# A change to a kernel

A Trainium2 kernel in raw Bass. Each change is traced through the code before it is run; then its result is given, and at the end why.

## The inputs

From the reference program:

~~~python
kernel_name = 'mk_adaln_d2_jaxref_r8_d8a1b7'
~~~

The reference program's inputs, by name, type and shape:

~~~text
L0_attn_x: float32 [2, 1024, 128]
L0_attn_Wq: float32 [128, 128]
L0_attn_bq: float32 [128]
L0_attn_Wk: float32 [128, 128]
L0_attn_bk: float32 [128]
L0_attn_Wv: float32 [128, 128]
L0_attn_bv: float32 [128]
L0_attn_Wo: float32 [128, 128]
L0_attn_bo: float32 [128]
L0_attn_alpha: float32 []
L0_ffn_ln1_w: float32 [128]
L0_ffn_ln1_b: float32 [128]
L0_ffn_ln2_w: float32 [128]
L0_ffn_ln2_b: float32 [128]
L0_ffn_smha_sim: float32 [128, 8]
L0_ffn_smha_gates: float32 [8]
L0_ffn_q_proj: float32 [8, 128, 128]
L0_ffn_k_proj: float32 [8, 128, 128]
L0_ffn_v_proj: float32 [8, 128, 128]
L0_ffn_o_proj: float32 [8, 128, 128]
L0_ffn_moe_sim: float32 [128, 8]
L0_ffn_moe_gates: float32 [8]
L0_ffn_w1: float32 [8, 128, 128]
L0_ffn_w2: float32 [8, 128, 128]
L0_c: float32 [2, 128]
L0_wmod: float32 [128, 768]
L1_attn_W_in: float32 [128, 512]
L1_attn_W_conv: float32 [256, 1, 4]
L1_attn_b_conv: float32 [256]
L1_attn_W_x: float32 [256, 33]
L1_attn_W_dt: float32 [1, 256]
L1_attn_b_dt: float32 [256]
L1_attn_W_out: float32 [256, 128]
L1_attn_A_log: float32 [256, 16]
L1_attn_D: float32 [256]
L1_ffn_gate_w: float32 [8, 128]
L1_ffn_gate_bias: float32 [8]
L1_ffn_Wu: float32 [8, 512, 128]
L1_ffn_bu: float32 [8, 512]
L1_ffn_Wd: float32 [8, 128, 512]
L1_ffn_bd: float32 [8, 128]
L1_ffn_sWu: float32 [512, 128]
L1_ffn_sbu: float32 [512]
L1_ffn_sWd: float32 [128, 512]
L1_ffn_sbd: float32 [128]
L1_c: float32 [2, 128]
L1_wmod: float32 [128, 768]
~~~

## The kernel

This version passes the check below. Parts that the changes do not touch are left out, as marked.

~~~python
from collections import namedtuple
from contextlib import ExitStack
import numpy as np
import concourse.bass as bass
from concourse import mybir
F32 = mybir.dt.float32
BF16 = mybir.dt.bfloat16
ALU = mybir.AluOpType
ACT = mybir.ActivationFunctionType
AX = mybir.AxisListType
P = 128
B, T, D = 2, 1024, 128
N = B * T
SUP = 512
NSUP = N // SUP
SUPB = T // SUP
NBLK = N // P
BLKS = SUP // P
NH, HD = 16, 8
HG = 4
NG = NH // HG
QB = T // P
E = 8
DI, DS, KC = 256, 16, 4
HALVES = DI // P
F = 512
# ... lines 27 to 35 stand in the diff
    for name, width in parts:
        out[name] = (at, width)
        at += width
# ... lines 39 to 52 left out
def semaphores(sem, prefix, names):
    return namedtuple("Semaphores", names)(*[sem(prefix + name) for name in names])
class Steps:
    def __init__(self, sem):
        self.sem, self.count = sem, 0
    def on(self, engine):
        def step(ins):
            self.count += 1
            ins.then_inc(self.sem, 1)
            engine.wait_ge(self.sem, self.count)
# ... lines 63 to 71 stand in the diff
        def sb(name, shape, dt=F32):
            return ctx.enter_context(nc.sbuf_tensor(name, shape, dt))
        def sem(name):
            return ctx.enter_context(nc.semaphore(name))
        m = Shared()
        m.nc, m.sem, m.out = nc, sem, out
        m.xC = sb("xC", [P, N])
        m.att = sb("att_tile", [P, ATT_W])
        m.ffn = sb("ffn_tile", [P, FFN_W])
        m.late = sb("late", [P, L1_W])
        m.row = sb("row", [P, ROW_W])
# ... lines 83 to 89 stand in the diff
        m.gate = sb("gate", [P, 2 * 6 * B])
        m.small = sb("small", [P, 64])
# ... lines 92 to 108 stand in the diff
            at, w = ATT_COLS[name]
            return m.att[:, at:at + w]
        def f(name):
            at, w = FFN_COLS[name]
            return m.ffn[:, at:at + w]
        def l(name):
            at, w = L1_COLS[name]
            return m.late[:, at:at + w]
        def r(name):
            at, w = ROW_COLS[name]
            return m.row[:, at:at + w]
# ... lines 120 to 123 left out
        hC = ar[:, 0:N]
# ... lines 125 to 131 left out
def load_and_constants(m):
# ... lines 133 to 136 left out
    with nc.Block() as block:
# ... lines 138 to 145 left out
        def _(pool):
# ... lines 147 to 154 left out
            (nc.gpsimd.iota(decay[:, :], pattern=[[1, 2 * T - P]], base=-(T - P), channel_multiplier=-1,
                                allow_small_or_imprecise_dtypes=True)).then_inc(lag_ready, 1)
            nc.gpsimd.affine_select(out=m.ident[:, :], in_=m.ident[:, :], compare_op=ALU.not_equal, fill=1.0,
                                    base=0, pattern=[[-1, P]], channel_multiplier=1)
            nc.gpsimd.affine_select(out=m.causal[:, :], in_=m.causal[:, :], compare_op=ALU.is_ge, fill=NEG,
                                    base=0, pattern=[[-1, P]], channel_multiplier=1)
            for part in range(NPART):
# ... lines 162 to 169 stand in the diff
            nc.vector.tensor_scalar(m.small[:, 0:1], m.r("alpha"), -1.0, None, ALU.mult).then_inc(negalpha, 1)
        @block.scalar
        def _(act):
# ... lines 173 to 179 left out
def modulation(m):
    nc = m.nc
    silu_ready, mod_summed = m.sem("silu_ready"), m.sem("mod_summed")
# ... lines 183 to 185 left out
    with nc.Block() as block:
# ... lines 187 to 190 left out
        def _(pe):
            pe.wait_ge(silu_ready, 1)
            for layer in range(2):
                w = m.a(f"wmod{layer}")
                for j in range(6):
                    at = (layer * 6 + j) * B
                    mm = nc.tensor.matmul(ps[:, at:at + B], w[:, j * D:(j + 1) * D],
                                          silu_c[:, layer * B:(layer + 1) * B], start=True, stop=True)
            mm.then_inc(mod_summed, 1)
# ... lines 200 to 206 stand in the diff
            step(nc.vector.scalar_tensor_tensor(out=m.gate[:, :], in0=m.mod[:, :], scalar=-1.0, in1=m.mod[:, :],
                                                op0=ALU.mult, op1=ALU.max))
            step(nc.vector.tensor_scalar(m.gate[:, :], m.gate[:, :], 0.25, None, ALU.max))
# ... lines 210 to 214 left out
        at = (layer * 6 + j) * B + b
# ... lines 216 to 218 left out
    m.gated = lambda layer, j, s: column(m.gate, layer, j, s // SUPB)
def layer_norm(m, src, dst, scale, bias, tmp):
    nc, ln = m.nc, m.ln
    call = m.ln_calls
# ... lines 223 to 229 left out
    std = m.small[:, 8:8 + NBLK]
    rstd = m.small[:, 24:24 + NBLK]
    raw = lambda s: m.bank[s // 2][:, (s % 2) * SUP:(s % 2 + 1) * SUP]
    back = lambda s: m.bank[2 + s // 2][:, (s % 2) * SUP:(s % 2 + 1) * SUP]
    with nc.Block() as block:
# ... lines 235 to 272 left out
        def _(act):
            for s in range(NSUP):
                k0 = s * BLKS
                act.wait_ge(ln.var, c4 + s + 1)
                nc.scalar.activation(std[:, k0:k0 + BLKS], mv[:, k0:k0 + BLKS, 1], ACT.Sqrt,
                                     bias=m.eps[:, 0:1]).then_inc(ln.std, 1)
# ... lines 279 to 281 left out
def attention_tiles(m):
    ar = m.arena
    t = Shared()
    at = 0
    def take(width):
        nonlocal at
        at += width
        return ar[:, at - width:at]
    t.kpad = take(2 * HG * T // 2).bitcast(BF16).rearrange("p (u h k) -> p u h k", u=2, h=HG)
    t.qpair = take(2 * 2 * T // 2).bitcast(BF16).rearrange("p (u h q) -> p u h q", u=2, h=2)
    t.weighted = take(4 * T).rearrange("p (u k) -> p u k", u=4)
# ... lines 293 to 297 left out
    t.raw = m.late[:, 0:B * NG * QB * P].rearrange("p (n q) -> p n q", q=P)
    return t
def head_projections(m, hC):
    nc, t = m.nc, attention_tiles(m)
# ... lines 302 to 314 stand in the diff
    with nc.Block() as block:
        @block.tensor
        def _(pe):
            for s in range(NSUP):
# ... lines 319 to 321 left out
                nc.tensor.matmul(half(m.bank[0], s), m.a("wq"), sup(hC, s), start=True, stop=True).then_inc(s_q, 1)
                nc.tensor.matmul(half(m.bank[1], s), m.a("wk"), sup(hC, s), start=True, stop=True).then_inc(s_k, 1)
# ... lines 324 to 329 left out
        def _(act):
            for s in range(NSUP):
# ... lines 332 to 338 left out
                nc.scalar.activation(sup(parts[1][0], s), half(m.bank[1], s), ACT.Identity,
                                     bias=m.a("bk")).then_inc(s_qk_free, 1)
                for i in range(2):
                    act.wait_ge(s_rest, 2 * s + i + 1)
                    nc.scalar.activation(sup(parts[i][1], s), sup(rest[i], s), ACT.Copy).then_inc(s_second, 1)
        @block.vector
        def _(dve):
            for s in range(NSUP):
                for i in range(2):
                    dve.wait_ge(s_qk_free, 2 * s + i + 1)
                    nc.vector.tensor_tensor(sup(rest[i], s), sup(full[i], s), sup(parts[i][0], s),
                                            ALU.subtract).then_inc(s_rest, 1)
                dve.wait_ge(s_v, s + 1)
                nc.vector.tensor_copy(
                    t.vaug[:, s * BLKS:(s + 1) * BLKS, :, 0:HD].rearrange("p k h c -> p (k h) c"),
                    half(m.bank[2], s).rearrange("p (k c) -> p k c", c=HD)).then_inc(s_v_free, 1)
                for i in range(2):
                    dve.wait_ge(s_second, 2 * s + i + 1)
                    nc.vector.tensor_tensor(sup(parts[i][2], s), sup(rest[i], s), sup(parts[i][1], s),
# ... lines 358 to 370 stand in the diff
             "raw_saved", "v_early", "v_late", "group_loaded", "tiles_zeroed")
    z = semaphores(m.sem, "att_", names)
    negm = m.small[:, 8:16]
    rowmax = m.small[:, 16:24]
    score = [m.bank[0], m.bank[1]]
    turnA, turnB = m.bank[2][:, 0:SUP], m.bank[2][:, SUP:2 * SUP]
# ... lines 377 to 382 stand in the diff
            steps(g)
        steps(GROUPS - 1)
    with nc.Block() as block:
        @block.sync
# ... lines 387 to 403 stand in the diff
            nc.gpsimd.memset(t.kpad[0:STACK, :, 1:HG:2, :], 0.0).then_inc(z.tiles_zeroed, 1)
            pool.wait_ge(z.tiles_zeroed, 1)
            nc.gpsimd.memset(t.kpad[STACK:P, :, 0:HG:2, :], 0.0).then_inc(z.tiles_zeroed, 1)
# ... lines 407 to 412 stand in the diff
                    n = QB * g + i
                    for u in range(HG):
                        k = HG * n + u
                        if i == 0 and u == 2:
                            after(pool, z.pv_done, n - 1)
                            apart(pool)
                            nc.gpsimd.tensor_copy(t.vstat[:, 0, :, :, 0:HD + 1], vg).then_inc(z.v_early, 1)
                        if i == 2 and u == 2:
                            after(pool, z.pv_done, n - 2)
                            apart(pool)
                            nc.gpsimd.tensor_copy(t.vstat[:, 1, :, :, 0:HD + 1], vg).then_inc(z.v_late, 1)
# ... lines 424 to 427 left out
                        nc.gpsimd.tensor_scalar(negm[:, slot:slot + 1], rowmax[:, slot:slot + 1], -1.0, None,
                                                ALU.mult).then_inc(z.negmax, 1)
            every_group(pool, steps)
        @block.tensor
        def _(pe):
# ... lines 433 to 439 stand in the diff
                                          t.qpair[:, g & 1, u // 2, i * P:(i + 1) * P],
                                          t.kpad[:, g & 1, u, h * SUP:(h + 1) * SUP], start=True, stop=True)
                mm.then_inc(z.scored, 1)
            def turn(g, i, u):
                k = HG * (QB * g + i) + u
                after(pe, z.exped, k + 1)
                for turned, bank, copied, k0 in ((z.turnedA, turnA, z.copiedA, 0), (z.turnedB, turnB, z.copiedB, KB)):
# ... lines 447 to 450 left out
                    mm.then_inc(turned, 1)
# ... lines 452 to 467 left out
            def steps(g):
                first, last = type(g) is int and g == 0, type(g) is int and g == GROUPS - 1
# ... lines 470 to 557 left out
def after(engine, sem, count):
    if type(count) is not int:
        engine.wait_ge(sem, count)
    elif count > 0:
        engine.wait_ge(sem, count)
def attention_output(m):
# ... lines 564 to 567 left out
    on = m.arena[:, 64:64 + 4 * D].rearrange("p (u c) -> p u c", u=4)
# ... lines 569 to 572 left out
    with nc.Block() as block:
# ... lines 574 to 602 left out
        def _(dve):
            for k in range(NBLK):
                raw = raw_bank(k).rearrange("p (h c) -> p h c", c=32)
# ... lines 606 to 610 left out
                nc.vector.tensor_tensor(on[:, k % 4, :].rearrange("p (h c) -> p h c", c=HD), raw[:, :, 0:HD],
                                        rec[:, k % 2, :].unsqueeze(2).broadcast_to([P, NH, HD]), ALU.mult).then_inc(z.normed, 1)
            for s in range(NSUP):
                xs = m.xC[:, s * SUP:(s + 1) * SUP]
                dve.wait_ge(z.wo_biased, s + 1)
                nc.vector.scalar_tensor_tensor(out=xs, in0=yC[:, s % 2, :], scalar=m.gated(0, 2, s), in1=xs,
                                               op0=ALU.mult, op1=ALU.add).then_inc(z.x_added, 1)
        @block.scalar
        def _(act):
            for s in range(NSUP):
                act.wait_ge(z.turned_back, BLKS * (s + 1))
                nc.scalar.activation(oC[:, s * SUP:(s + 1) * SUP], half(m.bank[1], s), ACT.Identity,
                                     bias=m.a("bv")).then_inc(z.biased, 1)
                act.wait_ge(z.wo_summed, s + 1)
                if s >= 2:
# ... lines 626 to 668 stand in the diff
    m.gt_calls += 1
    at = 0
    def take(width):
        nonlocal at
# ... lines 673 to 743 stand in the diff
    def take(width):
        nonlocal at
        at += width
        return ar[:, at - width:at]
    m.nC, m.hC, m.qT, m.kT, m.vS, m.aC = (take(N) for _ in range(6))
    tmp = ar[:, at:ar.shape[1]]
# ... lines 750 to 768 left out
def routed_projections(m, tmp):
# ... lines 770 to 776 left out
    PAIRS = NSUP // 2
# ... lines 778 to 847 left out
    mx, nm, l, rl = (col[:, 2 * i:2 * i + 2] for i in range(4))
    scale = float(D) ** -0.5
    score = lambda n: m.bank[n % 2]
    turn = m.bank[2]
    out = lambda n: m.bank[3][:, (n % 2) * SUP:(n % 2) * SUP + P]
    halves_of = lambda w: [(a, min(a + SUP, w)) for a in range(0, w, SUP)]
# ... lines 854 to 951 left out
    PAIRS = NSUP // 2
# ... lines 953 to 1000 left out
    PAIRS = NSUP // 2
# ... lines 1002 to 1057 left out
def mixer(m):
    nc, ar, fr = m.nc, m.arena, m.ffn
    PAD = 4
    W = PAD + T
    at = 0
    def take(width):
        nonlocal at
        at += width
        return ar[:, at - width:at]
# ... lines 1067 to 1069 left out
    t.hP = take(B * W).rearrange("p (b t) -> p b t", b=B)
    t.xs, t.sz, t.dt, t.u = (halves(take(HALVES * N)) for _ in range(4))
    t.dA = take(HALVES * T).rearrange("p (h t) -> p h t", h=HALVES)
    t.g = take(2 * HALVES * T).rearrange("p (u h t) -> p u h t", u=2, h=HALVES)
# ... lines 1074 to 1080 stand in the diff
    t.tmp = 2 * N
    mixer_constants(m, t)
    layer_norm(m, m.xC, lambda s: t.hP[:, s // SUPB, PAD + (s % SUPB) * SUP:PAD + (s % SUPB + 1) * SUP],
               lambda s: m.scale1(1, 1, s), lambda s: m.shift(1, 0, s), tmp=t.tmp + 4096)
# ... lines 1085 to 1088 left out
def mixer_constants(m, t):
    nc = m.nc
    exped = m.sem("a_exped")
# ... lines 1092 to 1103 stand in the diff
            nc.scalar.activation(t.A, m.l("a_log"), ACT.Exp).then_inc(exped, 1)
        @block.vector
        def _(dve):
# ... lines 1107 to 1117 left out
def mixer_input(m, t):
# ... lines 1119 to 1121 left out
    with nc.Block() as block:
# ... lines 1123 to 1139 left out
        def _(act):
            prime(act, z.freed)
            nc.scalar.preload_act_table(ACT.Silu)
            with act.Fori(0, B) as b:
                for par in range(SUPB):
                    s = b * SUPB + par
                    for h in range(HALVES):
                        act.wait_ge(z.x_done, HALVES * s + h + 1)
                        apart(act)
                        nc.scalar.activation(t.xs[:, h, bass.ds(s * SUP, SUP)], ps(h, par), ACT.Silu,
                                             bias=m.l("b_conv")[:, h:h + 1]).then_inc(z.freed, 1)
# ... lines 1151 to 1155 left out
def mixer_steps(m, t):
# ... lines 1157 to 1161 left out
    low = t.scratch[0:2 * DS, 2048:2048 + 2048]
    rest, part2, part3 = low[:, 0:SUP], low[:, SUP:SUP + SUP // 2].bitcast(BF16), low[:, 2 * SUP:2 * SUP + SUP // 2].bitcast(BF16)
    R = 2 * DS
    sup = lambda tile, s: tile[:, s * SUP:(s + 1) * SUP]
    with nc.Block() as block:
# ... lines 1167 to 1208 left out
        def _(act):
            nc.scalar.preload_act_table_set("natural_log_exp_and_others")
            for s in range(NSUP):
# ... lines 1212 to 1219 left out
                nc.scalar.activation(v[:, par], v[:, par], ACT.Ln, bias=m.ones[:, 0:1]).then_inc(z.logged, 1)
                act.wait_ge(z.second, 2 * s + 2)
                nc.scalar.activation(sup(t.stack[R:2 * R], s), part2, ACT.Copy).then_inc(z.third, 1)
                nc.scalar.activation(sup(t.stack[2 * R:3 * R], s), part3, ACT.Copy).then_inc(z.third, 1)
def selective_scan(m, t):
    nc = m.nc
    names = ("b_spread", "c_spread", "b_used", "c_saved", "decayed", "scanned", "weighted", "y_added", "driven",
             "y_gated")
    z = semaphores(m.sem, "ss_", names)
    psB, psC = m.bank[0], m.bank[1]
# ... lines 1230 to 1274 stand in the diff
                    for par in range(2):
# ... lines 1276 to 1321 stand in the diff
    z = semaphores(m.sem, "mo_", ("summed", "added"))
    with nc.Block() as block:
        @block.tensor
# ... lines 1325 to 1337 left out
def experts(m):
    ar = m.arena
    m.hC = ar[:, 0:N]
    layer_norm(m, m.xC, lambda s: m.hC[:, s * SUP:(s + 1) * SUP], lambda s: m.scale1(1, 4, s), lambda s: m.shift(1, 3, s),
               tmp=N)
    top_two_gating(m, ar[:, N:ar.shape[1]])
    expert_sums(m, ar[:, N:ar.shape[1]])
def top_two_gating(m, tmp):
    nc, g = m.nc, m.gt
    call = m.gt_calls
    m.gt_calls += 1
    m.rwTf = m.ffn[0:NPART * E, 0:N]
    KE = NBLK * E
    at = 0
    def take(width):
# ... lines 1353 to 1390 stand in the diff
    z = semaphores(m.sem, "ex_", names)
    XB = 4
    CH = (E + 1) * FC
# ... lines 1394 to 1405 left out
    PAIRS = NSUP // 2
    with nc.Block() as block:
        @block.tensor
        def _(pe):
            prime(pe, z.used)
            with pe.Fori(0, PAIRS) as p2:
                for par in range(2):
                    s = 2 * p2 + par
                    base = CH * s
# ... lines 1415 to 1502 left out
    row = {"alpha": g["L0_attn_alpha"].reshape(1), "smha_gates": g["L0_ffn_smha_gates"], "moe_gates": g["L0_ffn_moe_gates"],
           "gate_bias": g["L1_ffn_gate_bias"], "w_conv": g["L1_attn_W_conv"][:, 0, :].T.reshape(-1)}
# ... lines 1505 to 1518 left out
~~~

## The check

Each version is built for the chip and then run in the instruction-level simulator with its race detector on. The run must end, and the outputs must be finite and agree with the reference within bounds. A version can fail by a data race, a semaphore race, a deadlock, NaN or inf, wrong values, a read of memory that it has not written, or a refusal by the build. The simulator fills memory that was never written with NaN and refuses most reads of bytes that still belong to an earlier tile. The race detector takes semaphore waits and drains, with what follows from them, as order. Queue order serves between TensorE's matmuls and transposes, except in the row-tile case below; on another engine it does not order a compute instruction's write after an earlier compute instruction's read, whatever the distance. It also counts as data races, when nothing orders them, two engines on one PSUM bank and 32-partition quadrant, reads included; two matmuls from different row tiles of one tiling mode into one bank and quadrant; and two Pool instructions in which different Q7 cores both read or both write the same 16 partitions, the cores being counted from each operand's start partition. A wait on an engine's compute instruction covers its earlier compute instructions. Most reads of SBUF or PSUM bytes last written under another tensor's name are refused, padding included.

## Change 1, to the kernel above

~~~diff
--- before.py
+++ after.py
@@ -27,9 +27,10 @@
 FC = F // P
 EPS = 1e-5
 NEG = -3.0e38
+TILE = 32
 NPART = 3
-TERMS = [(0, 0), (0, 1), (1, 0), (0, 2), (2, 0), (1, 1), (1, 2), (2, 1)]
-STACK = len(TERMS) * HD
+TERMS = NPART * NPART - 1
+STACK = TERMS * HD
 PRIMED = 1
 def columns(parts):
     at, out = 0, {}
@@ -63,9 +64,9 @@
         return step
 def apart(engine):
     engine.nop(nofuse=True)
-def prime(engine, *sems):
+def prime(engine, *sems, count=PRIMED):
     for sem in sems:
-        engine.nop(nofuse=True).then_inc(sem, PRIMED)
+        engine.nop(nofuse=True).then_inc(sem, count)
 def build(nc, att_in, ffn_in, l1_in, row_in, x_in, out):
     ctx = ExitStack()
     with ctx:
@@ -83,7 +84,9 @@
         m.ident = sb("ident", [P, P])
         m.ones = sb("ones", [P, P])
         m.causal = sb("causal", [P, P])
-        m.tri = sb("tri", [P, E * E])
+        m.ident16 = sb("ident16", [P, P], BF16)
+        m.countdown = sb("countdown", [P, E])
+        m.one_at_e = sb("one_at_e", [P, TILE])
         m.sel_e = sb("sel_e", [NPART * E, E, P], BF16)
         m.mod = sb("mod", [P, 2 * 6 * B])
         m.gsign = sb("gsign", [P, 2 * 6 * B])
@@ -92,17 +95,17 @@
         m.eps = m.small[:, 2:3]
         m.rowg = sb("rowg", [P, 2 * E])
         m.rwT = sb("rwT", [NPART * E, N], BF16)
-        m.arena = sb("arena", [P, 27600])
+        m.sel_n = sb("sel_n", [NPART * 2 * DS, 2 * DS, P], BF16)
+        m.arena = sb("arena", [P, 25552])
         m.bank = [ctx.enter_context(nc.psum_tensor(f"bank{i}", [P, 2 * SUP], F32)) for i in range(4)]
-        m.stackq = nc.dram_tensor("stackq", [NH, STACK, N], BF16).ap()
-        m.stackk = nc.dram_tensor("stackk", [NH, STACK, N], BF16).ap()
+        m.qk_parts = nc.dram_tensor("qk_parts", [2, NPART, D, N], BF16).ap()
         m.att_in, m.ffn_in, m.l1_in, m.row_in, m.x_in = att_in, ffn_in, l1_in, row_in, x_in
         m.dve = Steps(sem("dve_step"))
         m.act = Steps(sem("act_step"))
         m.pool = Steps(sem("pool_step"))
         m.att_loaded, m.ffn_loaded, m.l1_loaded = sem("att_loaded"), sem("ffn_loaded"), sem("l1_loaded")
         m.ln = semaphores(sem, "ln_", ("raw_T", "var", "std", "norm", "out_T"))
-        m.gt = semaphores(sem, "gate_", ("sq", "simsq", "simstd", "sim", "logits", "norms", "act_out", "act_in", "split",
+        m.gt = semaphores(sem, "gate_", ("sq", "simsq", "simstd", "sim", "logits", "saved", "turned", "act_out", "act_in", "split",
                                         "splitT"))
         m.ln_calls = m.gt_calls = 0
         def a(name):
@@ -162,8 +165,11 @@
                 step(nc.gpsimd.affine_select(out=m.sel_e[:, :, :], in_=m.sel_e[:, :, :], compare_op=ALU.not_equal,
                                              fill=1.0, base=-part * E, pattern=[[-1, E], [0, P]],
                                              channel_multiplier=1))
-            step(nc.gpsimd.iota(m.tri[:, :], pattern=[[1, E], [-1, E]], base=0, channel_multiplier=0,
-                                allow_small_or_imprecise_dtypes=True))
+            nc.gpsimd.iota(m.countdown[:, :], pattern=[[-1, E]], base=E, channel_multiplier=0,
+                           allow_small_or_imprecise_dtypes=True)
+            step(nc.gpsimd.memset(m.one_at_e[:, :], 0.0))
+            nc.gpsimd.memset(m.one_at_e[:, E:E + 1], 1.0)
+            step(nc.gpsimd.tensor_copy(m.ident16[:, :], m.ident[:, :]))
         @block.vector
         def _(dve):
             dve.wait_ge(m.att_loaded, 48)
@@ -200,7 +206,6 @@
         @block.vector
         def _(dve):
             step = m.dve.on(dve)
-            nc.vector.tensor_scalar(m.tri[:, :], m.tri[:, :], 0.0, None, ALU.is_gt)
             dve.wait_ge(mod_summed, 1)
             step(nc.vector.tensor_copy(m.mod[:, :], ps[:, 0:W]))
             step(nc.vector.tensor_scalar(m.gsign[:, :], m.mod[:, :], 0.0, 2.0, ALU.is_ge, ALU.mult))
@@ -302,13 +307,13 @@
     s_q, s_k, s_v = m.sem("q_summed"), m.sem("k_summed"), m.sem("v_summed")
     s_first, s_second, s_third = m.sem("part1_ready"), m.sem("part2_ready"), m.sem("part3_ready")
     s_rest, s_qk_free, s_v_free = m.sem("rest_ready"), m.sem("qk_free"), m.sem("v_free")
-    stored = m.sem("parts_stored")
-    m.stacked = stored
+    m.parts_stored = [m.sem(f"parts_stored{b}") for b in range(B)]
     base = N
     full = [m.arena[:, base + i * N:base + (i + 1) * N] for i in range(2)]
     rest = [m.arena[:, base + (2 + i) * N:base + (3 + i) * N] for i in range(2)]
-    parts = [[m.arena[:, base + 4 * N + (i * NPART + j) * N // 2:base + 4 * N + (i * NPART + j + 1) * N // 2].bitcast(BF16)
-              for j in range(NPART)] for i in range(2)]
+    all_parts = m.arena[:, base + 4 * N:base + 4 * N + 2 * NPART * N // 2].bitcast(BF16).rearrange(
+        "p (i a t) -> p i a t", i=2, a=NPART)
+    parts = [[all_parts[:, i, j, :] for j in range(NPART)] for i in range(2)]
     assert base + 4 * N + 2 * NPART * N // 2 <= m.arena.shape[1] - (2 * T - P) - NBLK * NH * (HD + 1)
     sup = lambda tile, s: tile[:, s * SUP:(s + 1) * SUP]
     half = lambda tile, s: tile[:, (s % 2) * SUP:(s % 2 + 1) * SUP]
@@ -358,13 +363,11 @@
                                             ALU.subtract).then_inc(s_third, 1)
         @block.sync
         def _(sp):
-            for b in range(B):
-                sp.wait_ge(s_third, 2 * SUPB * (b + 1))
-                for row, pair in enumerate(TERMS):
-                    for i, stack in enumerate((m.stackq, m.stackk)):
-                        sp.dma_start(stack[:, row * HD:(row + 1) * HD, b * T:(b + 1) * T],
-                                     parts[i][pair[i]][:, b * T:(b + 1) * T]).then_inc(stored, 16)
-            sp.wait_ge(stored, 2 * B * len(TERMS) * 16)
+            for s in range(NSUP):
+                sp.wait_ge(s_third, 2 * (s + 1))
+                for i in range(2):
+                    sp.dma_start(m.qk_parts[i].rearrange("a d t -> d a t")[:, :, s * SUP:(s + 1) * SUP],
+                                 all_parts[:, i, :, s * SUP:(s + 1) * SUP]).then_inc(m.parts_stored[s // SUPB], 16)
 def decayed_attention(m):
     nc, t = m.nc, attention_tiles(m)
     names = ("scored", "weighted", "negmax", "exped", "turnedA", "turnedB", "copiedA", "copiedB", "pv_done",
@@ -377,6 +380,7 @@
     pv = [m.bank[3][:, 0:P], m.bank[3][:, SUP:SUP + P]]
     KB = QB // 2
     GROUPS = B * NG
+    LOADED = 16 * HG * 2 * NPART
     def every_group(engine, steps):
         steps(0)
         with engine.Fori(1, GROUPS - 1) as g:
@@ -387,17 +391,22 @@
         def _(sp):
             def load(g):
                 b, hg, u = g // NG, g % NG, g % 2
-                qsrc = m.stackq[:, :, b * T:(b + 1) * T].rearrange("(g j w) r k -> g (w r) j k", g=NG, w=2)
-                sp.dma_start(t.qpair[:, u], qsrc[hg]).then_inc(z.group_loaded, 16)
-                ksrc = m.stackk[:, :, b * T:(b + 1) * T].rearrange("(g j w) r k -> g w r j k", g=NG, w=2)
-                for w in range(2):
-                    sp.dma_start(t.kpad[w * STACK:(w + 1) * STACK, u, w:HG:2, :], ksrc[hg, w]).then_inc(z.group_loaded, 16)
+                for head in range(HG):
+                    j, w = head // 2, head % 2
+                    for i, tile in enumerate((t.qpair[:, u, j, :], t.kpad[:, u, head, :])):
+                        src = m.qk_parts[i][:, :, b * T:(b + 1) * T].rearrange("a (h d) t -> h a d t", d=HD)[hg * HG + head]
+                        for a in range(NPART):
+                            n = NPART if a < NPART - 1 else NPART - 1
+                            at = w * STACK + a * NPART * HD
+                            rows = src[a].unsqueeze(0).broadcast_to([n, HD, T]) if i == 0 else src[0:n]
+                            sp.dma_start(tile[at:at + n * HD], rows).then_inc(z.group_loaded, 16)
             sp.wait_ge(z.tiles_zeroed, 3)
             for g in range(GROUPS):
+                sp.wait_ge(m.parts_stored[g // NG], 16 * 2 * SUPB)
                 if g >= 2:
                     sp.wait_ge(z.scored, HG * QB * (g - 1))
                 if g:
-                    sp.wait_ge(z.group_loaded, 48 * g)
+                    sp.wait_ge(z.group_loaded, LOADED * g)
                 load(g)
         @block.gpsimd
         def _(pool):
@@ -407,6 +416,11 @@
             pool.wait_ge(z.tiles_zeroed, 2)
             nc.gpsimd.memset(t.vstat[:, :, :, :, :], 0.0).then_inc(z.tiles_zeroed, 1)
             pool.wait_ge(z.tiles_zeroed, 3)
+            step = m.pool.on(pool)
+            step(nc.gpsimd.memset(m.sel_n[:, :, :], 0.0))
+            for part in range(NPART):
+                step(nc.gpsimd.affine_select(out=m.sel_n[:, :, :], in_=m.sel_n[:, :, :], compare_op=ALU.not_equal, fill=1.0,
+                                             base=-part * 2 * DS, pattern=[[-1, 2 * DS], [0, P]], channel_multiplier=1))
             def steps(g):
                 vg = t.vaug[:, bass.ds(((g >> 2) & (B - 1)) * QB, QB), bass.ds((g & (NG - 1)) * HG, HG), :]
                 for i in range(QB):
@@ -433,7 +447,7 @@
             def scores(g, i, u):
                 n = QB * g + i
                 if i == 0 and u == 0:
-                    after(pe, z.group_loaded, 48 * (g + 1))
+                    after(pe, z.group_loaded, LOADED * (g + 1))
                 after(pe, z.weighted, HG * n + u - 1)
                 for h in range(2):
                     mm = nc.tensor.matmul(score[u % 2][:, h * SUP:(h + 1) * SUP],
@@ -626,43 +640,67 @@
                     act.wait_ge(z.x_added, s - 1)
                 nc.scalar.activation(yC[:, s % 2, :], half(m.bank[2], s), ACT.Identity,
                                      bias=m.a("bo")).then_inc(z.wo_biased, 1)
-def top_two(m, step, score, tmp):
+def take_first(m, step, chosen, score, highest, tmp):
     nc = m.nc
-    above = tmp[:, 0:NBLK * E * E].rearrange("p (k e f) -> p k e f", k=NBLK, e=E)
-    equal = tmp[:, NBLK * E * E:2 * NBLK * E * E].rearrange("p (k e f) -> p k e f", k=NBLK, e=E)
-    flat = lambda v: v.rearrange("p k e f -> p (k e) f")
-    rank = tmp[:, 2 * NBLK * E * E:2 * NBLK * E * E + NBLK * E]
-    shape = [P, NBLK, E, E]
-    mine, other = score.unsqueeze(3).broadcast_to(shape), score.unsqueeze(2).broadcast_to(shape)
-    tri = m.tri[:, :].rearrange("p (e f) -> p e f", f=E).unsqueeze(1).broadcast_to(shape)
-    step(nc.vector.tensor_tensor(equal, other, mine, ALU.is_equal))
-    step(nc.vector.tensor_tensor(equal, equal, tri, ALU.mult))
-    step(nc.vector.tensor_tensor(above, other, mine, ALU.is_gt))
-    step(nc.vector.tensor_tensor(above, above, equal, ALU.add))
-    step(nc.vector.tensor_reduce(rank, flat(above), AX.X, ALU.add))
-    step(nc.vector.tensor_scalar(rank, rank, 2.0, None, ALU.is_lt))
-    return rank.rearrange("p (k e) -> p k e", e=E)
-def split_weights(m, step, rw, rw3, low):
+    order, pick = tmp[:, 0:NBLK * E].rearrange("p (k e) -> p k e", e=E), tmp[:, NBLK * E:NBLK * E + NBLK]
+    over = lambda v: v.unsqueeze(2).broadcast_to([P, NBLK, E])
+    step(nc.vector.tensor_tensor(order, score, over(highest), ALU.is_equal))
+    step(nc.vector.tensor_tensor(order, order, m.countdown[:, :].unsqueeze(1).broadcast_to([P, NBLK, E]), ALU.mult))
+    step(nc.vector.tensor_reduce(pick, order, AX.X, ALU.max))
+    step(nc.vector.tensor_tensor(chosen, order, over(pick), ALU.is_equal))
+def top_two(m, step, score, highest, tmp):
     nc = m.nc
-    step(nc.vector.tensor_copy(low, rw))
-    step(nc.vector.tensor_copy(rw3[:, :, 0, :], low))
-    step(nc.vector.tensor_tensor(rw3[:, :, 2, :], rw, rw3[:, :, 0, :], ALU.subtract))
-    step(nc.vector.tensor_copy(low, rw3[:, :, 2, :]))
-    step(nc.vector.tensor_copy(rw3[:, :, 1, :], low))
-    nc.vector.tensor_tensor(rw3[:, :, 2, :], rw3[:, :, 2, :], rw3[:, :, 1, :], ALU.subtract).then_inc(m.gt.split, 1)
-def turn_weights(m, pe, rw3, call):
+    ke = lambda i: tmp[:, i * NBLK * E:(i + 1) * NBLK * E].rearrange("p (k e) -> p k e", e=E)
+    first, second, rest = ke(0), ke(1), ke(2)
+    low, work = tmp[:, 3 * NBLK * E:3 * NBLK * E + NBLK], tmp[:, 4 * NBLK * E:6 * NBLK * E]
+    take_first(m, step, first, score, highest, work)
+    step(nc.vector.scalar_tensor_tensor(out=rest, in0=first, scalar=NEG, in1=score, op0=ALU.mult, op1=ALU.add))
+    step(nc.vector.tensor_reduce(low, rest, AX.X, ALU.max))
+    take_first(m, step, second, rest, low, work)
+    step(nc.vector.tensor_tensor(first, first, second, ALU.add))
+    return first
+def split_weights(m, step, rw, parts, rest):
+    nc = m.nc
+    step(nc.vector.tensor_copy(parts[:, :, 0, :], rw))
+    step(nc.vector.tensor_tensor(rest, rw, parts[:, :, 0, :], ALU.subtract))
+    step(nc.vector.tensor_copy(parts[:, :, 1, :], rest))
+    nc.vector.tensor_tensor(parts[:, :, 2, :], rest, parts[:, :, 1, :], ALU.subtract).then_inc(m.gt.split, 1)
+def turned_parts(m, s):
+    return m.bank[s].bitcast(BF16)[0:NPART * E, 0:SUP]
+def turn_weights(m, pe, parts, call):
     pe.wait_ge(m.gt.split, call + 1)
     for s in range(NSUP):
         for j in range(BLKS):
-            mm = m.nc.tensor.transpose(m.bank[s][0:NPART * E, j * P:(j + 1) * P],
-                                       rw3[:, s * BLKS + j].rearrange("p a e -> p (a e)"), m.ident[:, :])
+            mm = m.nc.tensor.transpose(turned_parts(m, s)[:, j * P:(j + 1) * P],
+                                       parts[:, s * BLKS + j].rearrange("p a e -> p (a e)"), m.ident16[:, :])
         mm.then_inc(m.gt.splitT, 1)
 def copy_weights(m, act, call, also=None):
     for s in range(NSUP):
         act.wait_ge(m.gt.splitT, call * NSUP + s + 1)
-        m.nc.scalar.activation(m.rwT[:, s * SUP:(s + 1) * SUP], m.bank[s][0:NPART * E, 0:SUP], ACT.Copy)
+        m.nc.scalar.activation(m.rwT[:, s * SUP:(s + 1) * SUP], turned_parts(m, s), ACT.Copy)
         if also is not None:
-            m.nc.scalar.activation(also[:, s * SUP:(s + 1) * SUP], m.bank[s][0:NPART * E, 0:SUP], ACT.Copy)
+            m.nc.scalar.activation(also[:, s * SUP:(s + 1) * SUP], turned_parts(m, s), ACT.Copy)
+def gate_products(m, pe, nC, weights, sq, call):
+    nc, g = m.nc, m.gt
+    wide = m.bank[0][:, 0:SUP]
+    for s in range(NSUP):
+        mm = nc.tensor.matmul(wide[TILE * s:TILE * (s + 1), :], weights, nC[:, s * SUP:(s + 1) * SUP], start=True,
+                              stop=sq is None)
+    if sq is not None:
+        for s in range(NSUP):
+            pe.wait_ge(g.sq, call * NSUP + s + 1)
+            mm = nc.tensor.matmul(wide[TILE * s:TILE * (s + 1), :], m.one_at_e[:, :], sq[:, s * SUP:(s + 1) * SUP],
+                                  start=False, stop=True)
+    mm.then_inc(g.logits, 1)
+    pe.wait_ge(g.saved, call + 1)
+    for j in range(BLKS):
+        mm = nc.tensor.transpose(m.bank[1][:, j * P:(j + 1) * P], m.gate_rows[:, j * P:(j + 1) * P], m.ident[:, :])
+    mm.then_inc(g.turned, 1)
+def save_products(m, act, call):
+    act.wait_ge(m.gt.logits, call + 1)
+    m.nc.scalar.activation(m.gate_rows[:, :], m.bank[0][:, 0:SUP], ACT.Copy).then_inc(m.gt.saved, 1)
+def by_token(m):
+    return m.bank[1][:, 0:SUP].rearrange("p (j s c) -> p s j c", j=BLKS, s=NSUP)
 def similarity_gating(m, nC, sim, gates, tmp):
     nc, g = m.nc, m.gt
     call = m.gt_calls
@@ -673,71 +711,70 @@
         at += width
         return tmp[:, at - width:at]
     sq = take(N)
-    simsq, simn, simstd = take(E), take(E), take(E)
+    m.gate_rows = take(SUP)
+    simsq, simstd, simn = take(E), take(E), take(TILE)
     KE = NBLK * E
-    std, lg, gated, mask, top, rw = take(NBLK), take(KE), take(KE), take(KE), take(KE), take(KE)
-    mx, put = take(NBLK), take(NBLK)
-    rw3 = take(NPART * KE).rearrange("p (k a e) -> p k a e", k=NBLK, a=NPART)
-    low = take(KE // 2).bitcast(BF16).rearrange("p (k e) -> p k e", e=E)
-    rank_tmp = take(2 * NBLK * E * E + KE)
+    std, lg, gated, mask, rw = take(NBLK), take(KE), take(KE), take(KE), take(KE)
+    mx, top, put = take(NBLK), take(NBLK), take(NBLK)
+    parts = take(NPART * KE // 2).bitcast(BF16).rearrange("p (k a e) -> p k a e", k=NBLK, a=NPART)
+    rest = take(KE)
+    top_tmp = take(6 * KE)
     ke = lambda v: v.rearrange("p (k e) -> p k e", e=E)
+    sje = lambda v: v.rearrange("p (s j e) -> p s j e", s=NSUP, j=BLKS)
     over = lambda v: v.unsqueeze(2).broadcast_to([P, NBLK, E])
-    raw = m.bank[0][:, 0:KE]
-    ss = m.bank[1][:, 0:NBLK]
     simss = m.bank[2][:, 0:E]
     with nc.Block() as block:
         @block.scalar
         def _(act):
-            nc.scalar.activation(sq, nC, ACT.Square).then_inc(g.sq, 1)
+            for s in range(NSUP):
+                nc.scalar.activation(sq[:, s * SUP:(s + 1) * SUP], nC[:, s * SUP:(s + 1) * SUP], ACT.Square).then_inc(g.sq, 1)
             act.wait_ge(g.simsq, 2 * call + 2)
             nc.scalar.activation(simstd, simss, ACT.Sqrt).then_inc(g.simstd, 1)
-            act.wait_ge(g.norms, call + 1)
-            nc.scalar.activation(std, ss, ACT.Sqrt).then_inc(g.act_out, 1)
+            save_products(m, act, call)
+            act.wait_ge(g.turned, call + 1)
+            nc.scalar.activation(std.rearrange("p (s j) -> p s j", j=BLKS), by_token(m)[:, :, :, E],
+                                 ACT.Sqrt).then_inc(g.act_out, 1)
+            nc.scalar.preload_act_table(ACT.Exp)
             act.wait_ge(g.act_in, call + 1)
-            nc.scalar.activation(rw, lg, ACT.Exp).then_inc(g.act_out, 1)
+            nc.scalar.activation(rw, gated, ACT.Exp).then_inc(g.act_out, 1)
             copy_weights(m, act, call)
         @block.tensor
         def _(pe):
             pe.wait_ge(g.simsq, 2 * call + 1)
             nc.tensor.matmul(simss, m.ones[:, :], simsq, start=True, stop=True).then_inc(g.simsq, 1)
-            pe.wait_ge(g.sq, call + 1)
-            for k in range(NBLK):
-                mm = nc.tensor.matmul(ss[:, k:k + 1], sq[:, k * P:(k + 1) * P], m.ones[:, 0:1], start=True, stop=True)
-            mm.then_inc(g.norms, 1)
             pe.wait_ge(g.sim, call + 1)
-            for k in range(NBLK):
-                mm = nc.tensor.matmul(raw[:, k * E:(k + 1) * E], nC[:, k * P:(k + 1) * P], simn, start=True, stop=True)
-            mm.then_inc(g.logits, 1)
-            turn_weights(m, pe, rw3, call)
+            gate_products(m, pe, nC, simn, sq, call)
+            turn_weights(m, pe, parts, call)
         @block.vector
         def _(dve):
             step = m.dve.on(dve)
+            nc.vector.memset(simn, 0.0)
             nc.vector.tensor_tensor(simsq, sim, sim, ALU.mult).then_inc(g.simsq, 1)
             dve.wait_ge(g.simstd, call + 1)
             step(nc.vector.tensor_scalar(simstd, simstd, 1e-12, None, ALU.max))
             step(nc.vector.reciprocal(simstd, simstd))
-            nc.vector.tensor_tensor(simn, sim, simstd, ALU.mult).then_inc(g.sim, 1)
+            nc.vector.tensor_tensor(simn[:, 0:E], sim, simstd, ALU.mult).then_inc(g.sim, 1)
             dve.wait_ge(g.act_out, 2 * call + 1)
             step(nc.vector.tensor_scalar(std, std, 1e-12, None, ALU.max))
             step(nc.vector.reciprocal(std, std))
-            dve.wait_ge(g.logits, call + 1)
-            step(nc.vector.tensor_tensor(ke(lg), ke(raw), over(std), ALU.mult))
+            rstd = std.rearrange("p (s j) -> p s j", j=BLKS).unsqueeze(3).broadcast_to([P, NSUP, BLKS, E])
+            step(nc.vector.tensor_tensor(sje(lg), by_token(m)[:, :, :, 0:E], rstd, ALU.mult))
             step(nc.vector.tensor_tensor(ke(lg), ke(lg), gates.unsqueeze(1).broadcast_to([P, NBLK, E]), ALU.subtract))
+            step(nc.vector.tensor_reduce(mx, ke(lg), AX.X, ALU.max))
             step(nc.vector.tensor_scalar(gated, lg, 0.0, None, ALU.max))
+            step(nc.vector.tensor_scalar(top, mx, 0.0, None, ALU.max))
+            nc.vector.tensor_tensor(ke(gated), ke(gated), over(top), ALU.subtract).then_inc(g.act_in, 1)
+            chosen = top_two(m, step, ke(lg), mx, top_tmp)
             step(nc.vector.tensor_scalar(mask, lg, 0.0, None, ALU.is_gt))
-            step(nc.vector.tensor_reduce(mx, ke(lg), AX.X, ALU.max))
             step(nc.vector.tensor_scalar(put, mx, 0.0, None, ALU.is_le))
-            chosen = top_two(m, step, ke(lg), rank_tmp)
-            step(nc.vector.tensor_tensor(ke(top), chosen, over(put), ALU.mult))
-            step(nc.vector.tensor_tensor(mask, mask, top, ALU.max))
-            step(nc.vector.tensor_scalar(mx, mx, 0.0, None, ALU.max))
-            nc.vector.tensor_tensor(ke(lg), ke(gated), over(mx), ALU.subtract).then_inc(g.act_in, 1)
+            step(nc.vector.tensor_tensor(chosen, chosen, over(put), ALU.mult))
+            step(nc.vector.tensor_tensor(ke(mask), ke(mask), chosen, ALU.max))
             dve.wait_ge(g.act_out, 2 * call + 2)
             step(nc.vector.tensor_tensor(rw, rw, mask, ALU.mult))
             step(nc.vector.tensor_reduce(mx, ke(rw), AX.X, ALU.add))
             step(nc.vector.reciprocal(mx, mx))
             step(nc.vector.tensor_tensor(ke(rw), ke(rw), over(mx), ALU.mult))
-            split_weights(m, step, ke(rw), rw3, low)
+            split_weights(m, step, ke(rw), parts, ke(rest))
 def feed_forward(m):
     ar = m.arena
     at = 0
@@ -1074,7 +1111,7 @@
     t.scratch = ar[:, at - 6 * T:at]
     t.A, t.wrep, t.diag = take(HALVES * DS), take(HALVES * P), take(HALVES * P)
     assert at <= ar.shape[1], at
-    t.sel = fr[0:NPART * 2 * DS, 0:2 * DS * P // 2].bitcast(BF16).rearrange("p (n c) -> p n c", n=2 * DS)
+    t.sel = m.sel_n
     t.stack = fr[0:NPART * 2 * DS, 2048:2048 + N // 2].bitcast(BF16)
     t.Cs = fr[:, 3072:3072 + 2 * T].rearrange("p (u t) -> p u t", u=2)
     t.wtap = t.scratch[:, 0:KC * DI].rearrange("p (k d) -> p k d", k=KC)
@@ -1092,12 +1129,7 @@
     with nc.Block() as block:
         @block.gpsimd
         def _(pool):
-            step = m.pool.on(pool)
             nc.gpsimd.memset(t.hP[:, :, 0:t.PAD], 0.0)
-            step(nc.gpsimd.memset(t.sel, 0.0))
-            for part in range(NPART):
-                step(nc.gpsimd.affine_select(out=t.sel, in_=t.sel, compare_op=ALU.not_equal, fill=1.0,
-                                             base=-part * 2 * DS, pattern=[[-1, 2 * DS], [0, P]], channel_multiplier=1))
         @block.scalar
         def _(act):
             act.wait_ge(m.l1_loaded, 16)
@@ -1230,45 +1262,58 @@
     y = [m.bank[2], m.bank[3]]
     PAIRS = DS // 2
     halves_of = [(h, h * SUP, (h + 1) * SUP) for h in range(SUPB)]
+    AHEAD = 4
     with nc.Block() as block:
         @block.tensor
         def _(pe):
             for b in range(B):
-                def spread_bc(n):
+                def spread_b(b, n):
                     k = b * DS + n
-                    pe.wait_ge(z.b_used, 2 * k)
+                    pe.wait_ge(z.b_used, AHEAD + 2 * k)
                     apart(pe)
                     for _, a, c in halves_of:
                         mm = nc.tensor.matmul(psB[:, a:c], t.sel[:, n, :], t.stack[:, b * T + a:b * T + c], start=True, stop=True)
                     mm.then_inc(z.b_spread, 1)
-                    pe.wait_ge(z.c_saved, k)
+                def spread_c(b, n):
+                    k = b * DS + n
+                    pe.wait_ge(z.c_saved, AHEAD + k)
                     apart(pe)
                     for _, a, c in halves_of:
                         mm = nc.tensor.matmul(psC[:, a:c], t.sel[:, n + DS, :], t.stack[:, b * T + a:b * T + c], start=True,
                                               stop=True)
                     mm.then_inc(z.c_spread, 1)
-                def add_y(n, par, last=False):
-                    for h in range(HALVES):
-                        pe.wait_ge(z.weighted, 2 * (b * DS + n) + h + 1)
-                        for _, a, c in halves_of:
-                            mm = nc.tensor.matmul(y[h][:, a:c], m.ident[:, :], t.g[:, par, h, a:c], start=False, stop=last)
-                        mm.then_inc(z.y_added, 1)
+                def add_y(n, par, h, last=False):
+                    pe.wait_ge(z.weighted, AHEAD + 2 * (b * DS + n) + h + 1)
+                    for _, a, c in halves_of:
+                        mm = nc.tensor.matmul(y[h][:, a:c], m.ident[:, :], t.g[:, par, h, a:c], start=False, stop=last)
+                    mm.then_inc(z.y_added, 1)
                 if b:
                     pe.wait_ge(z.y_gated, HALVES * b)
+                else:
+                    for n in range(2):
+                        spread_b(b, n)
+                        spread_c(b, n)
                 for h in range(HALVES):
                     for _, a, c in halves_of:
                         nc.tensor.matmul(y[h][:, a:c], t.diag[:, h * P:(h + 1) * P], t.xs[:, h, b * T + a:b * T + c],
                                          start=True, stop=False)
-                spread_bc(0)
                 with pe.Fori(0, PAIRS - 1) as mm_:
                     for par in range(2):
-                        spread_bc(2 * mm_ + par + 1)
-                        add_y(2 * mm_ + par, par)
-                spread_bc(DS - 1)
-                add_y(DS - 2, 0)
-                add_y(DS - 1, 1, last=True)
+                        n = 2 * mm_ + par
+                        add_y(n, par, 0)
+                        spread_b(b, n + 2)
+                        spread_c(b, n + 2)
+                        add_y(n, par, 1)
+                for par in range(2):
+                    last = par == 1
+                    add_y(DS - 2 + par, par, 0, last)
+                    if b + 1 < B:
+                        spread_b(b + 1, par)
+                        spread_c(b + 1, par)
+                    add_y(DS - 2 + par, par, 1, last)
         @block.scalar
         def _(act):
+            prime(act, z.c_saved, count=AHEAD)
             nc.scalar.preload_act_table(ACT.Exp)
             for b in range(B):
                 with act.Fori(0, PAIRS) as mm_:
@@ -1276,46 +1321,54 @@
                         n = 2 * mm_ + par
                         k = b * DS + n
                         for h in range(HALVES):
-                            act.wait_ge(z.scanned, PRIMED + (2 * k - 1 + h if b else 2 * k + h))
+                            act.wait_ge(z.scanned, AHEAD + 2 * k - 1 + h)
                             apart(act)
                             nc.scalar.activation(t.dA[:, h, :], t.dt[:, h, b * T:(b + 1) * T], ACT.Exp,
                                                  scale=t.A[:, bass.ds(h * DS + n, 1)]).then_inc(z.decayed, 1)
                             if h == 0:
                                 act.wait_ge(z.c_spread, k + 1)
-                                if b:
-                                    act.wait_ge(z.weighted, 2 * k - 2)
+                                act.wait_ge(z.weighted, AHEAD + 2 * k - 2)
                                 nc.scalar.activation(t.Cs[:, par, :], psC[:, :], ACT.Copy).then_inc(z.c_saved, 1)
         @block.vector
         def _(dve):
-            prime(dve, z.scanned)
-            for b in range(B):
-                with dve.Fori(0, PAIRS) as mm_:
-                    for par in range(2):
-                        k = b * DS + 2 * mm_ + par
-                        for h in range(HALVES):
-                            g = t.g[:, par, h, :]
-                            j = 2 * k + h
-                            if b:
-                                dve.wait_ge(z.y_added, j - 3)
-                            dve.wait_ge(z.b_spread, k + 1)
-                            nc.vector.tensor_tensor(g, psB[:, :], t.u[:, h, b * T:(b + 1) * T], ALU.mult).then_inc(z.b_used, 1)
-                            dve.wait_ge(z.b_used, j + 1)
-                            dve.wait_ge(z.decayed, j + 1)
-                            nc.vector.tensor_tensor_scan(g, t.dA[:, h, :], g, 0.0, ALU.mult, ALU.add).then_inc(z.scanned, 1)
+            prime(dve, z.b_used, z.scanned, count=AHEAD)
+            def state(b, n, par):
+                k = b * DS + n
+                for h in range(HALVES):
+                    dve.wait_ge(z.y_added, AHEAD + 2 * k + h - 3)
+                    dve.wait_ge(z.b_spread, k + 1)
+                    nc.vector.tensor_tensor(t.g[:, par, h, :], psB[:, :], t.u[:, h, b * T:(b + 1) * T],
+                                            ALU.mult).then_inc(z.b_used, 1)
+                for h in range(HALVES):
+                    g = t.g[:, par, h, :]
+                    dve.wait_ge(z.b_used, AHEAD + 2 * k + h + 1)
+                    dve.wait_ge(z.decayed, 2 * k + h + 1)
+                    nc.vector.tensor_tensor_scan(g, t.dA[:, h, :], g, 0.0, ALU.mult, ALU.add).then_inc(z.scanned, 1)
+            def gate_y(b):
                 for h in range(HALVES):
                     szb = t.sz[:, h, b * T:(b + 1) * T]
-                    dve.wait_ge(z.y_added, HALVES * DS * (b + 1))
+                    dve.wait_ge(z.y_added, AHEAD + HALVES * DS * (b + 1))
                     nc.vector.tensor_tensor(szb, y[h][:, :], szb, ALU.mult).then_inc(z.y_gated, 1)
+            for b in range(B):
+                if b:
+                    state(b, 0, 0)
+                    gate_y(b - 1)
+                    state(b, 1, 1)
+                with dve.Fori(1 if b else 0, PAIRS) as mm_:
+                    for par in range(2):
+                        state(b, 2 * mm_ + par, par)
+            gate_y(B - 1)
         @block.gpsimd
         def _(pool):
+            prime(pool, z.weighted, z.y_added, count=AHEAD)
             for b in range(B):
                 with pool.Fori(0, PAIRS) as mm_:
                     for par in range(2):
                         k = b * DS + 2 * mm_ + par
                         for h in range(HALVES):
                             g = t.g[:, par, h, :]
-                            pool.wait_ge(z.c_saved, k + 1)
-                            pool.wait_ge(z.scanned, PRIMED + 2 * k + h + 1)
+                            pool.wait_ge(z.c_saved, AHEAD + k + 1)
+                            pool.wait_ge(z.scanned, AHEAD + 2 * k + h + 1)
                             nc.gpsimd.tensor_tensor(g, g, t.Cs[:, par, :], ALU.mult).then_inc(z.weighted, 1)
 def mixer_output(m, t):
     nc = m.nc
@@ -1353,38 +1406,42 @@
         nonlocal at
         at += width
         return tmp[:, at - width:at]
-    sc, rw, total = take(KE), take(KE), take(NBLK)
-    rw3 = take(NPART * KE).rearrange("p (k a e) -> p k a e", k=NBLK, a=NPART)
-    low = take(KE // 2).bitcast(BF16).rearrange("p (k e) -> p k e", e=E)
-    rank_tmp = take(2 * NBLK * E * E + KE)
+    m.gate_rows = take(SUP)
+    gw, sc, rw, total, mx, rest = take(TILE), take(KE), take(KE), take(NBLK), take(NBLK), take(KE)
+    parts = take(NPART * KE // 2).bitcast(BF16).rearrange("p (k a e) -> p k a e", k=NBLK, a=NPART)
+    top_tmp = take(6 * KE)
     ke = lambda v: v.rearrange("p (k e) -> p k e", e=E)
-    raw = m.bank[3][:, 0:KE]
     with nc.Block() as block:
         @block.tensor
         def _(pe):
-            for k in range(NBLK):
-                mm = nc.tensor.matmul(raw[:, k * E:(k + 1) * E], m.hC[:, k * P:(k + 1) * P], m.l("gate_w"), start=True, stop=True)
-            mm.then_inc(g.logits, 1)
-            turn_weights(m, pe, rw3, call)
+            pe.wait_ge(g.sim, call + 1)
+            gate_products(m, pe, m.hC, gw, None, call)
+            turn_weights(m, pe, parts, call)
         @block.scalar
         def _(act):
+            nc.scalar.preload_act_table(ACT.Sigmoid)
+            save_products(m, act, call)
             act.wait_ge(g.act_in, call + 1)
             nc.scalar.activation(sc, sc, ACT.Sigmoid).then_inc(g.act_out, 1)
             copy_weights(m, act, call, also=m.rwTf)
         @block.vector
         def _(dve):
             step = m.dve.on(dve)
-            dve.wait_ge(g.logits, call + 1)
-            nc.vector.tensor_tensor(ke(sc), ke(raw), m.r("gate_bias").unsqueeze(1).broadcast_to([P, NBLK, E]),
+            step(nc.vector.memset(gw, 0.0))
+            nc.vector.tensor_copy(gw[:, 0:E], m.l("gate_w")).then_inc(g.sim, 1)
+            dve.wait_ge(g.turned, call + 1)
+            bias = m.r("gate_bias").unsqueeze(1).unsqueeze(1).broadcast_to([P, NSUP, BLKS, E])
+            nc.vector.tensor_tensor(sc.rearrange("p (s j e) -> p s j e", s=NSUP, j=BLKS), by_token(m)[:, :, :, 0:E], bias,
                                     ALU.add).then_inc(g.act_in, 1)
             dve.wait_ge(g.act_out, 2 * call + 1)
-            chosen = top_two(m, step, ke(sc), rank_tmp)
+            step(nc.vector.tensor_reduce(mx, ke(sc), AX.X, ALU.max))
+            chosen = top_two(m, step, ke(sc), mx, top_tmp)
             step(nc.vector.tensor_tensor(ke(rw), ke(sc), chosen, ALU.mult))
             step(nc.vector.tensor_reduce(total, ke(rw), AX.X, ALU.add))
             step(nc.vector.tensor_scalar(total, total, 1e-6, None, ALU.add))
             step(nc.vector.reciprocal(total, total))
             step(nc.vector.tensor_tensor(ke(rw), ke(rw), total.unsqueeze(2).broadcast_to([P, NBLK, E]), ALU.mult))
-            split_weights(m, step, ke(rw), rw3, low)
+            split_weights(m, step, ke(rw), parts, ke(rest))
 def expert_sums(m, tmp):
     nc = m.nc
     names = ("up", "gelu", "spread", "scaled", "used", "biased", "added", "stored", "sbd")
~~~

### Trace

1. Hunks in order.
   - Constants: `TILE = 32`; `TERMS` becomes 8, so `STACK` stays 64. `prime` gains `count`.
   - Buffers: `tri` goes; `ident16`, `countdown`, `one_at_e`, `sel_n` come. `arena` shrinks 27600 to 25552. DRAM `stackq`/`stackk` become `qk_parts`.
   - Constants on Pool: three new tiles. `modulation` loses the `tri` compare.
   - `head_projections`: one `all_parts` view, semaphores `parts_stored[b]`, stores per `s`, final wait removed.
   - `decayed_attention`: 24 loads per group, `LOADED`, `sel_n` built on Pool.
   - Gating: `take_first`, `top_two`, bf16 weight transposes, `gate_products` on 32-column tiles, `by_token`.
   - Mixer: `t.sel = m.sel_n`; its build leaves `mixer_constants`.
   - `selective_scan`: `AHEAD = 4`, primed semaphores, spreads two steps ahead.
   - `top_two_gating`: the new products.

2. Space. `sel_n` takes 32·128·2 = 8192 bytes and the arena gives back 2048·4 = 8192. `ident16` 256, `countdown` 32 and `one_at_e` 128 replace `tri` 256, so growth is 160 bytes; the whole total cannot be formed. Mixer arena: 2·1028 + 4·4096 + 2048 + 4096 + 32 + 256 + 256 = 25128 for the printed takes, under 25552. The `head_projections` assert reads 16384 ≤ 25552 − 1920 − 2304 = 21328. Both hold.

3. Constants. Does `ident16` read `ident` too early? The `sel_e` steps between them wait on later Pool instructions, which cover the `ident` write. `one_at_e` is zeroed with a step, then column 8 is set, then another step covers that. `countdown` is 8..1. Closed.

4. Loads. Per group 4 heads × 2 × 3 = 24 DMAs, 24·16 = 384 = `LOADED`. Rows at `a*24`: 24 + 24 + 16 = 64 = `STACK`. Pairs are (a, 0..n−1), with (2,2) dropped, eight terms. A [24, T] tile meets a [3, 8, T] source; the old store paired [16, 8, T] with [128, T] with the same kind of split, so the builder takes it. Slot reuse waits `scored` at `HG * QB * (g - 1)`, which covers group g−2. Good.

5. DRAM order. Each `parts_stored[b]` receives 2 values of `s` × 2 values of `i` × 16 = 64, and `sp.wait_ge(m.parts_stored[g // NG], 16 * 2 * SUPB)` asks 64. Each store waits `s_third` at `2 * (s + 1)`, and that chain covers parts 0 and 1 through `s_qk_free` and `s_second`. The DRAM bytes are safe.

6. The SBUF side of those stores. The removed `sp.wait_ge(stored, 2 * B * len(TERMS) * 16)` held the sync engine until every part had been read out of the arena. Who now stops a later writer? `all_parts` covers arena columns 2048 + 8192 = 10240 to 16384. Each (i, a) pair takes 1024 columns; the first 512 hold batch 0, the next 512 batch 1. Batch 1 is thus read from 10752–11264, 11776–12288 and so on.

7. What the attention writes there. `kpad` takes 2·4·1024/2 = 4096 columns, `qpair` 2048, `weighted` 4096: `at` is exactly 10240 after them. `t.vstat`, used in the printed lines, is none of these, and the copies behind `copiedA` and `copiedB` also need tiles; lines 293 to 297 that place them are left out. A further `take` wider than 512 columns would begin at 10240 and reach bytes of batch 1's stores.

8. Which wait would order such a write? `nc.gpsimd.memset(t.vstat[:, :, :, :, :], 0.0)` waits only `tiles_zeroed`, 2. PE, and through it ACT and DVE, start group 0 after `group_loaded` 384, which follows `parts_stored[0]`. `parts_stored[1]` is first waited at g = 4. The sync queue itself gives nothing: the Trainium skill's DMA page says two DMAs through the same engine are not ordered, and only the full completion count shows a transfer finished. The block boundary prints no DMA wait; the semaphore waits that the kernel keeps for transfers crossing blocks point the same way. The write and the read are unordered if a tile lies there.

9. Products. `wide[32s:32s+32]` is four column tiles with one K=128 row tile. `start=True` clears one bank × quadrant only, by the Trainium skill's PSUM page, so the later `start=False` pass of `one_at_e` adds onto the right rows. Row 8 is the sum of squares. `simn` is zeroed first; the DVE steps after `simstd` cover it. Column of `by_token` is 128j + 32s + c, token block 4s + j. Agrees with `sje`.

10. PSUM hand-offs. ACT saves bank 0, `saved` frees PE; PE writes bank 1, `turned` frees ACT, `act_out` frees DVE. `turn_weights` overwrites the banks only after `split`, which follows these reads. Its bf16 transposes write bf16, contiguous runs of 128, as the PSUM page allows.

11. Top two. `order` holds 8..1 at ties, the maximum picks the lowest index; `first * NEG + score` removes it. Work areas end at 768 = 6·128. `ACT` reads `gated`, which DVE leaves alone afterwards. Correct values.

12. Scan. Spread k waits `b_used` 4 + 2k: 4 at k = 0 (primed), 6 at k = 1, 36 at k = 16. State k waits `y_added` 2k + h + 1: 1 and 2 at k = 0, met by the prime; at k = 2 it is 5, the first PE increment. The Pool prime precedes PE's increment through `weighted` 5. At the batch edge spread_b(1,1) waits b_used 38, given by state(1,0), whose y_added 33 and 34 are add_y(14). `gate_y(0)` needs 36, given after spread_c(1,1), whose c_saved 21 needs scanned 35, weighted 34 and c_spread 17, given by spread_c(1,0) earlier on PE. No cycle. `dA`, `Cs` and `g` reuse counts agree.

13. Can a nop add 4? The skill's overview states compute semaphores step by 1; a refusal of 4 is not shown. This remains a lesser risk. `sel_n` is written by Pool with steps, a block before the mixer, under its own name.

14. Weighing. Arithmetic, counts and PSUM order close. The one place that lost its order is the arena under the in-flight stores: the final wait is gone, batch 1 is unguarded through groups 0 to 3, and the next tiles begin at the stores' first column. Their exact place is unseen, so the finding is likely and not certain. The forecast is a data race between a part store's SBUF read and an attention tile's write, with the nop increment by 4 ranked second.

Verdict before the run: it fails with a data race (chance of passing: 39 in 100).

### Result

The version failed with a data race.

~~~text
RaceCondition: Single-core race (core 0)
WRITE(arena) without proper synchronization with prior op READ(arena) that updates parts_stored1 to 16, but this WRITE only waited on parts_stored1 >= 0. The prior op is SDMA packets on HWDGE queue of SP (qSPDynamicHW) engines 0,1,2,3,4,5,6,7,8,9,10,11,12,13,14,15 (#8 on engine 0).
Prior Instruction I-434 :  SP DMACopy wait:S[part3_ready]>=6 out=[dt.bfloat16@qk_parts_set+1024:[[2048, 128], [262144, 3], [1, 512]]] in=[dt.bfloat16@arena_set+21504:[[51104, 128], [2048, 3], [1, 512]]] queue=qSPDynamicHW mode=Copy oob_is_err=True cce_op=AluOpType.bypass single_packet=False ant_dge_precooked=True  update:S[parts_stored1]+=16
Current Instruction I-4552 : ACT Activation wait:S[att_turnedB]>=1 out=[dt.float32@arena_set+10752:[[25552, 128], [1, 512]]] in=[dt.float32@bank2_set+512:[[1024, 128], [1, 512]], 0, 1, 0] func=ActivationFunctionType.Copy  update:S[att_copiedB]++1
~~~

## Trying a fix

Steps 6 to 8 found it. I-434 is the s=2, i=0 store: bf16 offset 21504 is column 10752. I-4552, the ACT copy incrementing `att_copiedB`, overwrites those 512 columns, with `parts_stored1` awaited only at 0. Both counts must reach 64 before attention reuses the arena.

~~~diff
--- before.py
+++ after.py
@@ -369,4 +369,6 @@
                     sp.dma_start(m.qk_parts[i].rearrange("a d t -> d a t")[:, :, s * SUP:(s + 1) * SUP],
                                  all_parts[:, i, :, s * SUP:(s + 1) * SUP]).then_inc(m.parts_stored[s // SUPB], 16)
+            for b in range(B):
+                sp.wait_ge(m.parts_stored[b], 16 * 2 * SUPB)
 def decayed_attention(m):
     nc, t = m.nc, attention_tiles(m)
~~~

Each semaphore gets four stores of 16, so both waits end at 64. The sync engine then leaves the block only after every part was read, as with the removed wait, and the block boundary likely carries that to ACT, DVE and Pool. No bytes or increments are added, and the later waits stay satisfied. The remaining risk is a second fault in gating or the scan, which the first run never reached; their printed counts close. Chance of passing: 77 in 100.

The patched version passed the check.

The pass confirms that waiting for both batches' stores before the block ends removes the race and exposes no second fault; the patched version was not run on a chip. It cures the fault and gives up batch 1's stores overlapping the attention block. "Those 512 columns" is wrong: the store reads 256 float32 columns there, the write covers 512. No run tested the `parts_stored[1]` wait alone, so "Both counts must" is unproven.

## Why change 1 failed

The full completion count shows that a transfer finished, and queue order alone does not. Before the change, the projection block's last line waited for 512, all 32 stores. A chip is open to the same harm: nothing there orders all of the store's reads, which are spread over 16 engines, before ACT's write, so wrong parts could be stored. Whether the timing would show it is not run.

The trace in hindsight. Steps 6 to 8 decided it. Step 7 rested on left-out lines 293 to 297; the message settles that ACT's copy, which step 7 named beside `vstat`, writes there.

Step 8's "The sync queue itself gives nothing" is too wide: within one ring, a later packet's write comes after an earlier packet's read. That falls short here. I-434's packets lie on 16 engines, and nothing is ordered across engines. The slowest dim of each load's source is 3 or 2, so a load of group 0 likely uses at most 3 engines, and its completion says nothing of the store's reads on the others.

Step 13's nop increment by 4 did not stop the build; `count=AHEAD` stands in the patched version too, which passed.

To carry over. When a change removes or weakens a wait on DMA stores, check which wait covers each store's SBUF source before a later write reuses those bytes, for every store.
